# A change to a kernel

A Trainium2 kernel in Tile for eight cores. Each change is traced through the code before it is run; then its result is given, and at the end why.

## The kernel

This version passes the check below. Lines that stand in the diff are not repeated here, as marked.

~~~python
# ... lines 1 to 3 stand in the diff
F32 = mybir.dt.float32
U16 = mybir.dt.uint16
A = mybir.ActivationFunctionType
OP = mybir.AluOpType
# ... lines 8 to 103 stand in the diff
            V.tensor_copy(dst, pt[:])
# ... lines 105 to 188 stand in the diff
                Kv = K[:].rearrange("p f (n two h) -> p f n two h", two=2, h=h)
                Av = Ah.rearrange("p f (n two) -> p f n two", two=2)
# ... lines 191 to 266 stand in the diff
            ms = sm.tile([128, 4], F32, name="ms", tag="ms")
# ... lines 268 to 276 stand in the diff
                        T.matmul(p[:, i2], oT[:, hf, i * 128:(i + 1) * 128], wo1g[:, hf], start=hf == 0, stop=hf == 1)
# ... lines 278 to 335 stand in the diff
                        T.matmul(p[:, i2], r1[:, k, i * 128:(i + 1) * 128], wu2[:, k], start=k == 0, stop=k == 1)
                for i2 in range(2):
                    i = j * 2 + i2
                    st = sm.tile([128, 6], F32, name="st2", tag="stx")
# ... lines 340 to 354 stand in the diff
            lg = sm.tile([128, 4, 8], F32, name="lg", tag="lg")
            lt = sm.tile([128, 4, 8], F32, name="lt", tag="lt")
            t8 = sm.tile([128, 4, 8], F32, name="t8", tag="t8")
            ex = sm.tile([128, 4, 8], F32, name="ex", tag="ex")
            mk = sm.tile([128, 4, 8], F32, name="mk", tag="mk")
            sd = sm.tile([128, 4], F32, name="sd", tag="sd")
            w = sm.tile([128, 4, 8], F32, name="w", tag="w")
            wb = sm.tile([128, 4, 8], BF, name="wb", tag="wb")
            V.tensor_tensor(lg[:], pl[:], gtb[:].unsqueeze(1).to_broadcast([128, 4, 8]), OP.add)
            V.tensor_tensor(lt[:], lg[:], tie[:].unsqueeze(1).to_broadcast([128, 4, 8]), OP.add)
            for i in range(4):
                V.max(t8[:, i], lt[:, i])
            V.tensor_tensor(ex[:], lg[:], t8[:, :, 0:1].to_broadcast([128, 4, 8]), OP.subtract)
            S.activation(ex[:], ex[:], A.Exp)
            V.tensor_reduce(sd[:], ex[:], X, OP.add)
            V.reciprocal(sd[:], sd[:])
            V.tensor_tensor(mk[:], lt[:], t8[:, :, 1:2].to_broadcast([128, 4, 8]), OP.is_ge)
# ... lines 372 to 405 stand in the diff
                            T.matmul(p[:, i2], hT[:, k, i * 128:(i + 1) * 128], w2[:, e, k], start=k == 0, stop=k == 3)
# ... lines 407 to 427 stand in the diff
~~~

## The check

Each version is built for the chip and then run in the instruction-level simulator with its race detector on. The run must end, and the outputs must be finite and agree with the reference within bounds. A version can fail by a data race, a semaphore race, a deadlock, NaN or inf, wrong values, a read of memory that it has not written, or a refusal by the build. The simulator fills memory that was never written with NaN and refuses most reads of bytes that still belong to an earlier tile. Tile gives a tile its slot at its first write; tiles of one tag take their slots in the order in which the code first writes them, while other ready work may be reordered; a deadlock over slots is found when the kernel is built. The race detector takes semaphore waits and drains, with what follows from them, as order. Queue order serves between TensorE's matmuls and transposes, except in the row-tile case below; on another engine it does not order a compute instruction's write after an earlier compute instruction's read, whatever the distance. It also counts as data races, when nothing orders them, two engines on one PSUM bank and 32-partition quadrant, reads included; two matmuls from different row tiles of one tiling mode into one bank and quadrant; and two Pool instructions in which different Q7 cores both read or both write the same 16 partitions, the cores being counted from each operand's start partition. A wait on an engine's compute instruction covers its earlier compute instructions. Most reads of SBUF or PSUM bytes last written under another tensor's name are refused, padding included.

## Change 1, to the kernel above

~~~diff
--- before.py
+++ after.py
@@ -1,3 +1,4 @@
+import contextlib
 import numpy as np
 from concourse import mybir
 BF = mybir.dt.bfloat16
@@ -8,96 +9,113 @@
 X = mybir.AxisListType.X
 C_Q = 0.5 * 32 ** -0.5
 LN_EPS = 1e-5
-LEVELS = (1, 2, 4, 8, 16)
 def input_shard_spec():
     s = (("core_a", "core_b", "hbm"), None, None)
     return {"x": s, "ctx_1024": s}
 def level_masks():
     s = np.arange(32)[:, None]
     t = np.arange(32)[None, :]
-    ms = [s == t]
-    for h in LEVELS:
-        ms.append((s // (2 * h) == t // (2 * h)) & ((s // h) % 2 == 0) & ((t // h) % 2 == 1))
-    m = np.stack(ms, axis=1).astype(np.uint16)
-    return np.tile(m, (4, 1, 1))
+    def lev(h):
+        return (s // (2 * h) == t // (2 * h)) & ((s // h) % 2 == 0) & ((t // h) % 2 == 1)
+    ms = [s == t, lev(1), lev(2), lev(4) | lev(8) | lev(16)]
+    return np.tile(np.stack(ms, axis=1).astype(np.uint16), (4, 1, 1))
 def kernel(tc, ins, outs):
     nc = tc.nc
     V, S, G, T = nc.vector, nc.scalar, nc.gpsimd, nc.tensor
     out = outs[0]
-    import contextlib
     with contextlib.ExitStack() as es:
         cst = es.enter_context(tc.sbuf_pool(name="cst", bufs=1))
         wk = es.enter_context(tc.sbuf_pool(name="wk", bufs=2))
         sm = es.enter_context(tc.sbuf_pool(name="sm", bufs=4))
-        mst = contextlib.ExitStack()
-        mid = mst.enter_context(tc.sbuf_pool(name="mid", bufs=1))
-        psA = es.enter_context(tc.psum_pool(name="psA", bufs=4))
-        psS = es.enter_context(tc.psum_pool(name="psS", bufs=2))
-        def bank(shape, dt=F32):
-            return psA.tile(shape, dt, name="pA", tag="pA")
-        def bank2(shape, dt=F32):
-            return psS.tile(shape, dt, name="pS", tag="pS")
+        ps = es.enter_context(tc.psum_pool(name="ps", bufs=1))
+        glst = contextlib.ExitStack()
+        gl = glst.enter_context(tc.sbuf_pool(name="gl", bufs=1))
+        NB = {"g": 4, "s": 2, "o": 2}
+        def bank(tag, shape, dt=F32):
+            return ps.tile(shape, dt, name="p" + tag, tag="p" + tag, bufs=NB[tag])
+        def merge(*streams):
+            live = [[0.0, i, g] for i, g in enumerate(streams)]
+            while live:
+                live.sort(key=lambda u: (u[0], u[1]))
+                try:
+                    live[0][0] = next(live[0][2])
+                except StopIteration:
+                    live.pop(0)
         xt = cst.tile([128, 8, 256], BF, name="xt", tag="xt")
         ct = cst.tile([128, 8, 256], BF, name="ct", tag="ct")
-        nc.sync.dma_start(out=xt[:], in_=ins["x"].rearrange("b (i p) d -> p (b i) d", p=128))
         wq1 = cst.tile([128, 2, 256], BF, name="wq1")
         wf1 = cst.tile([128, 2, 256], BF, name="wf1")
         wi1 = cst.tile([128, 2, 256], BF, name="wi1")
         wo1 = cst.tile([128, 2, 256], BF, name="wo1")
-        for t, n in ((wq1, "L0_attn_Wq"), (wf1, "L0_attn_Wf"), (wi1, "L0_attn_Wi"), (wo1, "L0_attn_Wo")):
-            nc.scalar.dma_start(out=t[:], in_=ins[n].rearrange("(k p) n -> p k n", p=128))
-        ident = cst.tile([128, 128], BF, name="ident")
-        idt = nc.inline_tensor(np.eye(128, dtype=np.float32), name="identf")
-        nc.gpsimd.dma_start(out=ident[:], in_=idt[:])
-        mask = cst.tile([128, 6, 32], U16, name="mask")
-        mt = nc.inline_tensor(level_masks().reshape(128, 192), name="lmask")
-        nc.gpsimd.dma_start(out=mask[:].rearrange("p a b -> p (a b)"), in_=mt[:])
-        nc.sync.dma_start(out=ct[:], in_=ins["ctx_1024"].rearrange("b (i p) d -> p (b i) d", p=128))
-        wkv = mid.tile([128, 2, 2048], BF, name="wkv")
-        nc.sync.dma_start(out=wkv[:], in_=ins["L0_xattn_w_kv"].rearrange("(k p) n -> p k n", p=128))
-        gw = cst.tile([128, 2], BF, name="gw")
-        nc.gpsimd.dma_start(out=gw[:], in_=ins["L0_attn_g_weight"].rearrange("(k p) -> p k", p=128))
-        wq2 = mid.tile([128, 2, 1024], BF, name="wq2")
-        nc.sync.dma_start(out=wq2[:], in_=ins["L0_xattn_w_q"].rearrange("(k p) n -> p k n", p=128))
-        wu1 = mid.tile([128, 8, 256], BF, name="wu1")
-        nc.sync.dma_start(out=wu1[:], in_=ins["L0_xattn_w_out1"].rearrange("(k p) n -> p k n", p=128))
-        wu2 = mid.tile([128, 2, 256], BF, name="wu2")
-        nc.sync.dma_start(out=wu2[:], in_=ins["L0_xattn_w_out2"].rearrange("(k p) n -> p k n", p=128))
-        gam = cst.tile([128, 256], BF, name="gam")
-        nc.gpsimd.dma_start(out=gam[:], in_=ins["L0_xattn_gamma"][:].partition_broadcast(128))
-        gtw = cst.tile([128, 2, 8], BF, name="gtw")
-        nc.gpsimd.dma_start(out=gtw[:], in_=ins["L0_ffn_gate_w"].rearrange("(k p) n -> p k n", p=128))
-        gtb = cst.tile([128, 8], BF, name="gtb")
-        nc.gpsimd.dma_start(out=gtb[:], in_=ins["L0_ffn_gate_b"][:].partition_broadcast(128))
-        b1r = cst.tile([32, 128], BF, name="b1r")
-        nc.gpsimd.dma_start(out=b1r[:], in_=ins["L0_ffn_b1"].rearrange("e (m p) -> (e m) p", p=128))
-        b2r = cst.tile([8, 256], BF, name="b2r")
-        nc.gpsimd.dma_start(out=b2r[:], in_=ins["L0_ffn_b2"][:, :])
+        wkv = gl.tile([128, 2, 2048], BF, name="wkv")
+        wq2 = cst.tile([128, 2, 1024], BF, name="wq2")
+        wu1 = cst.tile([128, 8, 256], BF, name="wu1")
+        wu2 = cst.tile([128, 2, 256], BF, name="wu2")
         w1 = cst.tile([128, 8, 2, 512], BF, name="w1")
         w2 = cst.tile([128, 8, 4, 256], BF, name="w2")
+        gw = cst.tile([128, 2], BF, name="gw")
+        gam = cst.tile([128, 256], BF, name="gam")
+        gtw = cst.tile([128, 2, 8], BF, name="gtw")
+        gtb = cst.tile([128, 8], BF, name="gtb")
+        b1r = cst.tile([32, 128], BF, name="b1r")
+        b2r = cst.tile([8, 256], BF, name="b2r")
+        mask = cst.tile([128, 4, 32], U16, name="mask")
+        mt = nc.inline_tensor(level_masks().reshape(128, 128), name="lmask")
+        def wload(eng, t, n):
+            eng.dma_start(out=t[:], in_=ins[n].rearrange("(k p) n -> p k n", p=128))
+        xs = ins["x"].rearrange("b (i p) d -> p (b i) d", p=128)
+        nc.sync.dma_start(out=xt[:, 0:4], in_=xs[:, 0:4])
+        wload(nc.scalar, wf1, "L0_attn_Wf")
+        wload(nc.scalar, wq1, "L0_attn_Wq")
+        wload(nc.sync, wi1, "L0_attn_Wi")
+        nc.sync.dma_start(out=mask[:].rearrange("p a b -> p (a b)"), in_=mt[:])
+        cs = ins["ctx_1024"].rearrange("b (i p) d -> p (b i) d", p=128)
+        nc.sync.dma_start(out=ct[:, 0:4], in_=cs[:, 0:4])
+        wload(nc.sync, wkv, "L0_xattn_w_kv")
+        nc.sync.dma_start(out=ct[:, 4:8], in_=cs[:, 4:8])
+        wload(nc.sync, wo1, "L0_attn_Wo")
+        nc.sync.dma_start(out=gw[:], in_=ins["L0_attn_g_weight"].rearrange("(k p) -> p k", p=128))
+        nc.sync.dma_start(out=xt[:, 4:8], in_=xs[:, 4:8])
+        wload(nc.sync, wq2, "L0_xattn_w_q")
+        wload(nc.sync, wu1, "L0_xattn_w_out1")
+        wload(nc.sync, wu2, "L0_xattn_w_out2")
+        nc.sync.dma_start(out=gam[:], in_=ins["L0_xattn_gamma"][:].partition_broadcast(128))
+        wload(nc.sync, gtw, "L0_ffn_gate_w")
+        nc.sync.dma_start(out=gtb[:], in_=ins["L0_ffn_gate_b"][:].partition_broadcast(128))
+        nc.sync.dma_start(out=b1r[:], in_=ins["L0_ffn_b1"].rearrange("e (m p) -> (e m) p", p=128))
+        nc.sync.dma_start(out=b2r[:], in_=ins["L0_ffn_b2"][:, :])
         for e in range(8):
             nc.sync.dma_start(out=w1[:, e], in_=ins["L0_ffn_w1"][e].rearrange("(k p) n -> p k n", p=128))
             nc.sync.dma_start(out=w2[:, e], in_=ins["L0_ffn_w2"][e].rearrange("(k p) n -> p k n", p=128))
+        ident = cst.tile([128, 128], BF, name="ident")
+        G.memset(ident[:], 0.0)
+        G.affine_select(out=ident[:], in_=ident[:], compare_op=OP.not_equal, fill=1.0, base=0, pattern=[[-1, 128]], channel_multiplier=1)
         ones = cst.tile([128, 1], BF, name="ones")
-        V.memset(ones[:], 1.0)
+        G.memset(ones[:], 1.0)
         mhalf = cst.tile([128, 8], F32, name="mhalf")
         G.memset(mhalf[:], -0.5)
         tie = cst.tile([128, 8], F32, name="tie")
         for e in range(8):
             G.memset(tie[:, e:e + 1], -e * 2.0 ** -22)
+        V2 = [cst.tile([128, 4, 16, 65], BF, name=f"V2{g}") for g in range(2)]
+        for g in range(2):
+            G.memset(V2[g][:, :, :, 64:65], 1.0)
+        kT = [cst.tile([128, 8, 512], BF, name=f"kT{g}") for g in range(2)]
+        ATf = gl.tile([128, 4, 8, 128], BF, name="ATf")
         gwf = cst.tile([128, 2], F32, name="gwf")
-        V.tensor_copy(gwf[:], gw[:])
         wo1g = cst.tile([128, 2, 256], BF, name="wo1g")
-        for k in range(2):
-            V.tensor_scalar(wo1g[:, k], wo1[:, k], gwf[:, k:k + 1], None, OP.mult)
-        pb = bank([128, 32], BF)
-        T.transpose(pb[:], b1r[:], ident[0:32, 0:32])
         b1c = cst.tile([128, 32], F32, name="b1c")
-        V.tensor_copy(b1c[:], pb[:])
+        def late_consts():
+            V.tensor_copy(gwf[:], gw[:])
+            for k in range(2):
+                V.tensor_scalar(wo1g[:, k], wo1[:, k], gwf[:, k:k + 1], None, OP.mult)
+            pb = bank("o", [128, 32], BF)
+            T.transpose(pb[:], b1r[:], ident[0:32, 0:32])
+            V.tensor_copy(b1c[:], pb[:])
         def rstd_of(dst, src, n):
             G.tensor_tensor(dst, src, mhalf[:, 0:n], OP.pow)
-        def transposed(src, dst, tt0, ntt):
-            pt = bank([128, 2, ntt * 128], BF)
+        def transposed(tag, src, dst, tt0, ntt, eng=None):
+            pt = bank(tag, [128, 2, ntt * 128], BF)
             for cb in range(2):
                 for i in range(ntt):
                     T.transpose(pt[:, cb, i * 128:(i + 1) * 128], src[:, tt0 + i, cb * 128:(cb + 1) * 128], ident[:])
@@ -105,84 +123,87 @@
         x1 = cst.tile([128, 8, 256], BF, name="x1")
         x2 = cst.tile([128, 8, 256], BF, name="x2", tag="xt")
         mine = cst.tile([128, 8, 256], BF, name="mine", tag="ct")
-        ATf = [mid.tile([128, 4, 8, 128], BF, name=f"ATf{g}") for g in range(2)]
-        for g in range(2):
-            G.memset(ATf[g][:], 0.0)
-        V2 = [mid.tile([128, 4, 16, 65], BF, name=f"V2{g}") for g in range(2)]
-        for g in range(2):
-            G.memset(V2[g][:, :, :, 64:65], 1.0)
-        kT = [mid.tile([128, 8, 512], BF, name=f"kT{g}") for g in range(2)]
-        def layernorm_to(dst, y, g, tag):
-            mv = sm.tile([128, 4, 2], F32, name="mv", tag="mv" + tag)
-            for i in range(4):
+        def layernorm_to(dst, y, tag, n=4):
+            mv = sm.tile([128, n, 2], F32, name="mv", tag="mv" + tag)
+            for i in range(n):
                 st = sm.tile([128, 6], F32, name="st", tag="st" + tag)
-                V.bn_stats(st[:], y[:, i])
+                V.bn_stats(st[:], y(i))
                 V.bn_aggr(mv[:, i], st[:])
-            ve = sm.tile([128, 4], F32, name="ve", tag="ve" + tag)
+            ve = sm.tile([128, n], F32, name="ve", tag="ve" + tag)
             V.tensor_scalar(ve[:], mv[:, :, 1], LN_EPS, None, OP.add)
-            rs = sm.tile([128, 4], F32, name="rs", tag="rs" + tag)
-            rstd_of(rs[:], ve[:], 4)
-            for i in range(4):
-                V.tensor_scalar(dst(i), y[:, i], mv[:, i, 0:1], rs[:, i:i + 1], OP.subtract, OP.mult)
+            rs = sm.tile([128, n], F32, name="rs", tag="rs" + tag)
+            rstd_of(rs[:], ve[:], n)
+            for i in range(n):
+                V.tensor_scalar(dst(i), y(i), mv[:, i, 0:1], rs[:, i:i + 1], OP.subtract, OP.mult)
         def kv_proj(g):
             cT = wk.tile([128, 2, 512], BF, name="cT", tag="xT", bufs=3)
-            transposed(ct, cT[:], g * 4, 4)
+            transposed("o", ct, cT[:], g * 4, 4)
             for hp in range(8):
-                p = bank([128, 512])
+                p = bank("s", [128, 512])
                 for k in range(2):
                     T.matmul(p[:], wkv[:, k, hp * 128:(hp + 1) * 128], cT[:, k], start=k == 0, stop=k == 1)
                 S.copy(kT[g][:, hp], p[:])
+                yield (hp + 1) / 16
             for tt in range(4):
                 for n in range(2):
-                    p = bank([128, 8, 64])
+                    p = bank("s", [128, 8, 64])
                     for k in range(2):
                         T.matmul(p[:].rearrange("p a b -> p (a b)"), cT[:, k, tt * 128:(tt + 1) * 128],
                                  wkv[:, k, 1024 + n * 512:1024 + (n + 1) * 512], start=k == 0, stop=k == 1)
                     S.copy(V2[g][:, tt, n * 8:(n + 1) * 8, 0:64], p[:])
+                    yield (9 + tt * 2 + n) / 16
         def gla(g):
+            N = 22
             xT = wk.tile([128, 2, 512], BF, name="xT", tag="xT", bufs=3)
-            transposed(xt, xT[:], g * 4, 4)
-            Q = wk.tile([128, 2, 512], BF, name="Q", tag="Q")
-            K = wk.tile([128, 2, 512], BF, name="K", tag="K")
-            a = wk.tile([128, 2, 512], F32, name="a", tag="a", bufs=1)
-            v = wk.tile([128, 4, 256], BF, name="v", tag="v")
+            transposed("o", xt, xT[:], g * 4, 4)
+            Q = gl.tile([128, 2, 512], BF, name="Q", tag="Q", bufs=2)
+            K = gl.tile([128, 2, 512], BF, name="K", tag="K", bufs=2)
+            a = gl.tile([128, 2, 512], F32, name="a", tag="a")
+            v = gl.tile([128, 4, 256], BF, name="v", tag="v", bufs=2)
             for hf in range(2):
-                p = bank([128, 512])
+                p = bank("g", [128, 512])
                 for k in range(2):
                     T.matmul(p[:], wf1[:, k, hf * 128:(hf + 1) * 128], xT[:, k], start=k == 0, stop=k == 1)
-                th = wk.tile([128, 512], F32, name="th", tag="th", bufs=2)
+                th = gl.tile([128, 512], F32, name="th", tag="th", bufs=2)
                 S.activation(th[:], p[:], A.Tanh, scale=0.5)
                 G.tensor_scalar(a[:, hf], th[:], 0.5, 0.5, OP.mult, OP.add)
                 V.tensor_scalar(K[:, hf], th[:], -0.5, 0.5, OP.mult, OP.add)
-                p = bank([128, 512])
+                p = bank("g", [128, 512])
                 for k in range(2):
                     T.matmul(p[:], wq1[:, k, hf * 128:(hf + 1) * 128], xT[:, k], start=k == 0, stop=k == 1)
-                tq = wk.tile([128, 512], F32, name="tq", tag="th", bufs=2)
+                tq = gl.tile([128, 512], F32, name="tq", tag="th", bufs=2)
                 S.activation(tq[:], p[:], A.Tanh, scale=0.5)
                 V.scalar_tensor_tensor(Q[:, hf], tq[:], 1.0, p[:], OP.add, OP.mult)
+                yield (1 + hf) / N
             for t2 in range(2):
-                p = bank([128, 2, 256])
+                p = bank("o", [128, 2, 256])
                 for j in range(2):
                     tt = t2 * 2 + j
                     for k in range(2):
                         T.matmul(p[:, j], xT[:, k, tt * 128:(tt + 1) * 128], wi1[:, k], start=k == 0, stop=k == 1)
                 S.copy(v[:, t2 * 2:t2 * 2 + 2], p[:])
-            AT32 = wk.tile([128, 4, 8, 32], BF, name="AT32", tag="AT32")
+            yield 3 / N
+            AT32 = gl.tile([128, 4, 8, 32], BF, name="AT32", tag="AT32", bufs=2)
             G.memset(AT32[:], 0.0)
+            if g == 0:
+                G.memset(ATf[:], 0.0)
             def idx(b, hf, i):
                 return (b * 2 + hf) * 2 + i
-            def small_level(li):
-                for hd in range(4):
-                    r = slice(hd * 32, hd * 32 + 32)
-                    p = bank([128, 8, 32])
-                    for b in range(2):
-                        for hf in range(2):
-                            for i in range(2):
-                                for c in range(4):
-                                    t0 = b * 256 + i * 128 + c * 32
-                                    T.matmul(p[c * 32:c * 32 + 32, idx(b, hf, i)], K[r, hf, t0:t0 + 32], Q[r, hf, t0:t0 + 32],
-                                             start=True, stop=True, tile_position=(hd * 32, c * 32))
-                    V.copy_predicated(AT32[:, hd], mask[:, li].unsqueeze(1).to_broadcast([128, 8, 32]), p[:])
+            BHI = [(b, hf, i) for b in range(2) for hf in range(2) for i in range(2)]
+            def pairs(p, hd, h):
+                r = slice(hd * 32, hd * 32 + 32)
+                for b, hf, i in BHI:
+                    for c in range(4):
+                        t0 = b * 256 + i * 128 + c * 32
+                        if h <= 4:
+                            blocks = [(32, 0, 32)]
+                        else:
+                            blocks = [(j * 2 * h + h, j * 2 * h + h, j * 2 * h + 2 * h) for j in range(32 // (2 * h))]
+                        for m, ta, tb in blocks:
+                            T.matmul(p[c * 32:c * 32 + m, idx(b, hf, i), ta:tb], K[r, hf, t0:t0 + m], Q[r, hf, t0 + ta:t0 + tb],
+                                     start=True, stop=True, tile_position=(hd * 32, c * 32))
+            def put(p, hd, li):
+                V.copy_predicated(AT32[:, hd], mask[:, li].unsqueeze(1).to_broadcast([128, 8, 32]), p[:])
             def update(h, Ah):
                 n = 512 // (2 * h)
                 Qv = Q[:].rearrange("p f (n two h) -> p f n two h", two=2, h=h)
@@ -191,76 +212,99 @@
                 for hf in range(2):
                     V.tensor_tensor(Qv[:, hf, :, 1], Qv[:, hf, :, 1], Av[:, hf, :, 0].unsqueeze(2).to_broadcast([128, n, h]), OP.mult)
                     G.tensor_tensor(Kv[:, hf, :, 0], Kv[:, hf, :, 0], Av[:, hf, :, 1].unsqueeze(2).to_broadcast([128, n, h]), OP.mult)
-                A2 = wk.tile([128, 2, n], F32, name="A2", tag=f"A{h}", bufs=1)
+                if h == 64:
+                    return None
+                A2 = gl.tile([128, 2, n], F32, name="A2", tag=f"A{h}")
                 G.tensor_tensor(A2[:], Av[:, :, :, 0], Av[:, :, :, 1], OP.mult)
                 return A2[:]
-            small_level(0)
+            def plain(h, li):
+                for hd in range(4):
+                    p = bank("g", [128, 8, 32])
+                    pairs(p, hd, h)
+                    put(p, hd, li)
+            plain(0, 0)
+            yield 4 / N
             V.tensor_tensor(Q[:], Q[:], a[:], OP.mult)
-            Ah = a[:]
-            for li, h in enumerate(LEVELS):
-                small_level(li + 1)
-                Ah = update(h, Ah)
+            yield 5 / N
+            plain(1, 1)
+            yield 6 / N
+            Ah = update(1, a[:])
+            yield 7 / N
+            plain(2, 2)
+            yield 8 / N
+            Ah = update(2, Ah)
+            yield 9 / N
+            pg = [bank("g", [128, 8, 32]) for _ in range(4)]
+            for hd in range(4):
+                pairs(pg[hd], hd, 4)
+            Ah = update(4, Ah)
+            yield 10 / N
+            for hd in range(4):
+                pairs(pg[hd], hd, 8)
+            Ah = update(8, Ah)
+            yield 11 / N
+            for hd in range(4):
+                pairs(pg[hd], hd, 16)
+                put(pg[hd], hd, 3)
+            Ah = update(16, Ah)
+            yield 12 / N
             for c in range(4):
                 r = slice(c * 32, c * 32 + 32)
-                V.tensor_copy(ATf[g][r, :, :, c * 32:c * 32 + 32], AT32[r])
+                V.tensor_copy(ATf[r, :, :, c * 32:c * 32 + 32], AT32[r])
+            yield 13 / N
             for hd in range(4):
                 r = slice(hd * 32, hd * 32 + 32)
-                p = bank([128, 8, 32])
-                for b in range(2):
-                    for hf in range(2):
-                        for i in range(2):
-                            for c in (0, 2):
-                                t0 = b * 256 + i * 128 + c * 32
-                                T.matmul(p[c * 32:c * 32 + 32, idx(b, hf, i)], K[r, hf, t0:t0 + 32], Q[r, hf, t0 + 32:t0 + 64],
-                                         start=True, stop=True, tile_position=(hd * 32, c * 32))
+                p = bank("g", [128, 8, 32])
+                for b, hf, i in BHI:
+                    for c in (0, 2):
+                        t0 = b * 256 + i * 128 + c * 32
+                        T.matmul(p[c * 32:c * 32 + 32, idx(b, hf, i)], K[r, hf, t0:t0 + 32], Q[r, hf, t0 + 32:t0 + 64],
+                                 start=True, stop=True, tile_position=(hd * 32, c * 32))
                 for c in (0, 2):
                     r = slice(c * 32, c * 32 + 32)
-                    S.copy(ATf[g][r, hd, :, (c + 1) * 32:(c + 2) * 32], p[r])
+                    S.copy(ATf[r, hd, :, (c + 1) * 32:(c + 2) * 32], p[r])
             Ah = update(32, Ah)
+            yield 14 / N
             for hd in range(4):
                 r = slice(hd * 32, hd * 32 + 32)
-                p = bank([64, 8, 64])
-                for b in range(2):
-                    for hf in range(2):
-                        for i in range(2):
-                            t0 = b * 256 + i * 128
-                            T.matmul(p[:, idx(b, hf, i)], K[r, hf, t0:t0 + 64], Q[r, hf, t0 + 64:t0 + 128],
-                                     start=True, stop=True, tile_position=(hd * 32, 0))
-                S.copy(ATf[g][0:64, hd, :, 64:128], p[:])
-            Ah = update(64, Ah)
-            AT128 = wk.tile([128, 4, 4, 128], BF, name="AT128", tag="AT128", bufs=1)
+                p = bank("g", [64, 8, 64])
+                for b, hf, i in BHI:
+                    t0 = b * 256 + i * 128
+                    T.matmul(p[:, idx(b, hf, i)], K[r, hf, t0:t0 + 64], Q[r, hf, t0 + 64:t0 + 128],
+                             start=True, stop=True, tile_position=(hd * 32, 0))
+                S.copy(ATf[0:64, hd, :, 64:128], p[:])
+            update(64, Ah)
+            yield 15 / N
+            if g == 0:
+                late_consts()
+            AT128 = gl.tile([128, 4, 4, 128], BF, name="AT128", tag="AT128")
             for hd in range(4):
                 r = slice(hd * 32, hd * 32 + 32)
-                p = bank([128, 4, 128])
+                p = bank("g", [128, 4, 128])
                 for b in range(2):
                     for hf in range(2):
                         t0 = b * 256
                         T.matmul(p[:, b * 2 + hf], K[r, hf, t0:t0 + 128], Q[r, hf, t0 + 128:t0 + 256],
                                  start=True, stop=True, tile_position=(hd * 32, 0))
                 S.copy(AT128[:, hd], p[:])
-            oT = wk.tile([128, 2, 512], BF, name="oT", tag="oT", bufs=1)
-            oq = wk.tile([128, 2, 512], BF, name="oq", tag="oq", bufs=1)
+            yield 16 / N
+            oT = gl.tile([128, 2, 512], BF, name="oT", tag="oT")
+            oq = gl.tile([128, 2, 512], BF, name="oq", tag="oq")
             for hf in range(2):
-                p = bank([128, 2, 256])
-                for b in range(2):
+                p = bank("g", [128, 2, 256])
+                def av(b, lo, hi, vt, rhs, start, stop):
                     for hd in range(4):
                         c0 = hf * 128 + hd * 32
-                        r = slice(hd * 32, hd * 32 + 32)
-                        T.matmul(p[r, b, 0:128], v[:, b * 2, c0:c0 + 32], ATf[g][:, hd, idx(b, hf, 0)], start=True, stop=True,
+                        T.matmul(p[hd * 32:hd * 32 + 32, b, lo:hi], v[:, vt, c0:c0 + 32], rhs(hd), start=start, stop=stop,
                                  tile_position=(0, hd * 32))
-                    for hd in range(4):
-                        c0 = hf * 128 + hd * 32
-                        r = slice(hd * 32, hd * 32 + 32)
-                        T.matmul(p[r, b, 128:256], v[:, b * 2 + 1, c0:c0 + 32], ATf[g][:, hd, idx(b, hf, 1)], start=True, stop=False,
-                                 tile_position=(0, hd * 32))
-                    for hd in range(4):
-                        c0 = hf * 128 + hd * 32
-                        r = slice(hd * 32, hd * 32 + 32)
-                        T.matmul(p[r, b, 128:256], v[:, b * 2, c0:c0 + 32], AT128[:, hd, b * 2 + hf], start=False, stop=True,
-                                 tile_position=(0, hd * 32))
+                for b in range(2):
+                    av(b, 0, 128, b * 2, lambda hd: ATf[:, hd, idx(b, hf, 0)], True, True)
+                    av(b, 128, 256, b * 2 + 1, lambda hd: ATf[:, hd, idx(b, hf, 1)], True, False)
+                    av(b, 128, 256, b * 2, lambda hd: AT128[:, hd, b * 2 + hf], False, True)
                 S.activation(oq[:, hf], p[:].rearrange("p a b -> p (a b)"), A.Square)
-                S.copy(oT[:, hf], p[:].rearrange("p a b -> p (a b)"))
-            pss = bank([128, 4])
+                V.tensor_copy(oT[:, hf], p[:].rearrange("p a b -> p (a b)"))
+                yield (17 + hf) / N
+            pss = bank("g", [128, 4])
             for i in range(4):
                 for hf in range(2):
                     T.matmul(pss[:, i:i + 1], oq[:, hf, i * 128:(i + 1) * 128], ones[:], start=hf == 0, stop=hf == 1)
@@ -268,9 +312,9 @@
             V.tensor_scalar(ms[:], pss[:], 1.0 / 256, 1e-5 / C_Q ** 2, OP.mult, OP.add)
             rr = sm.tile([128, 4], F32, name="rr", tag="rr")
             rstd_of(rr[:], ms[:], 4)
-            y = wk.tile([128, 4, 256], F32, name="y1", tag="y", bufs=1)
+            y = wk.tile([128, 4, 256], F32, name="y1", tag="y", bufs=2)
             for j in range(2):
-                p = bank([128, 2, 256])
+                p = bank("g", [128, 2, 256])
                 for i2 in range(2):
                     i = j * 2 + i2
                     for hf in range(2):
@@ -278,58 +322,70 @@
                 for i2 in range(2):
                     i = j * 2 + i2
                     V.scalar_tensor_tensor(y[:, i], p[:, i2], rr[:, i:i + 1], xt[:, g * 4 + i], OP.mult, OP.add)
-            layernorm_to(lambda i: x1[:, g * 4 + i], y, g, "1")
+                yield (20 + j) / N
+            layernorm_to(lambda i: x1[:, g * 4 + i], lambda i: y[:, i], "1")
+            yield 1.0
         def xattn(g):
+            N = 8 + 32 + 6
+            done = 0
             xT = wk.tile([128, 2, 512], BF, name="x1T", tag="xT", bufs=3)
-            transposed(x1, xT[:], g * 4, 4)
+            transposed("o", x1, xT[:], g * 4, 4)
             qT = wk.tile([128, 8, 512], BF, name="qT", tag="qT", bufs=1)
             for hp in range(8):
-                p = bank([128, 512])
+                p = bank("s", [128, 512])
                 for k in range(2):
                     T.matmul(p[:], wq2[:, k, hp * 128:(hp + 1) * 128], xT[:, k], start=k == 0, stop=k == 1)
                 V.tensor_copy(qT[:, hp], p[:])
+                done += 1
+                yield done / N
             aT = wk.tile([128, 8, 512], BF, name="aT", tag="aT", bufs=1)
             for b in range(2):
-                att = wk.tile([128, 2, 16, 64], BF, name="att", tag="att", bufs=1)
+                att = wk.tile([128, 2, 16, 64], BF, name="att", tag="att", bufs=2)
                 for hq in range(4):
-                    po = [bank([128, 4, 65]) for _ in range(2)]
+                    po = [bank("o", [128, 4, 65]) for _ in range(2)]
                     for h2 in range(2):
                         hp = hq * 2 + h2
-                        p = bank2([128, 2, 2, 256])
+                        pp = [bank("s", [128, 2, 256]) for _ in range(2)]
                         for jt in range(2):
                             for e in range(2):
                                 r = slice(e * 64, e * 64 + 64)
-                                T.matmul(p[:, e, jt], kT[g][r, hp, b * 256 + jt * 128:b * 256 + jt * 128 + 128],
+                                T.matmul(pp[e][:, jt], kT[g][r, hp, b * 256 + jt * 128:b * 256 + jt * 128 + 128],
                                          qT[r, hp, b * 256:b * 256 + 256], start=True, stop=True)
-                        P = wk.tile([128, 2, 2, 256], BF, name="P", tag="P", bufs=2)
-                        S.activation(P[:], p[:], A.Exp, scale=0.125)
-                        for it in range(2):
-                            for e in range(2):
+                        P = []
+                        for e in range(2):
+                            P.append(wk.tile([128, 2, 256], BF, name="P", tag="P", bufs=4))
+                            S.activation(P[e][:], pp[e][:], A.Exp, scale=0.125)
+                        for e in range(2):
+                            for it in range(2):
                                 for jt in range(2):
-                                    T.matmul(po[it][:, h2 * 2 + e], P[:, e, jt, it * 128:it * 128 + 128],
+                                    T.matmul(po[it][:, h2 * 2 + e], P[e][:, jt, it * 128:it * 128 + 128],
                                              V2[g][:, b * 2 + jt, hp * 2 + e], start=jt == 0, stop=jt == 1)
+                        done += 2
+                        yield done / N
                     for it in range(2):
                         rc = sm.tile([128, 4], F32, name="rc", tag="rc")
                         V.reciprocal(rc[:], po[it][:, :, 64])
                         V.tensor_tensor(att[:, it, hq * 4:hq * 4 + 4], po[it][:, :, 0:64],
                                         rc[:].unsqueeze(2).to_broadcast([128, 4, 64]), OP.mult)
                 for it in range(2):
-                    pt = bank([128, 8, 128], BF)
+                    pt = bank("o", [128, 8, 128], BF)
                     for kb in range(8):
                         T.transpose(pt[:, kb], att[:, it, kb * 2:kb * 2 + 2].rearrange("p a b -> p (a b)"), ident[:])
                     V.tensor_copy(aT[:, :, (b * 2 + it) * 128:(b * 2 + it + 1) * 128], pt[:])
             r1 = wk.tile([128, 2, 512], BF, name="r1", tag="r1", bufs=1)
             for m in range(2):
-                p = bank([128, 512])
+                p = bank("s", [128, 512])
                 for k in range(8):
                     T.matmul(p[:], wu1[:, k, m * 128:(m + 1) * 128], aT[:, k], start=k == 0, stop=k == 7)
                 S.activation(r1[:, m], p[:], A.Relu)
-            y = wk.tile([128, 4, 256], F32, name="y2", tag="y", bufs=1)
+                done += 1
+                yield done / N
+            y = wk.tile([128, 4, 256], F32, name="y2", tag="y", bufs=2)
             mv = sm.tile([128, 4, 2], F32, name="mv2", tag="mvx")
             ve = sm.tile([128, 4], F32, name="ve2", tag="vex")
             rs = sm.tile([128, 4], F32, name="rs2", tag="rsx")
             for j in range(2):
-                p = bank([128, 2, 256])
+                p = bank("o", [128, 2, 256])
                 for i2 in range(2):
                     i = j * 2 + i2
                     for k in range(2):
@@ -340,15 +396,18 @@
                     V.bn_stats(st[:], p[:, i2])
                     V.bn_aggr(mv[:, i], st[:])
                     V.scalar_tensor_tensor(y[:, i], p[:, i2], mv[:, i, 0:1], gam[:], OP.subtract, OP.mult)
+                done += 1
+                yield done / N
             V.tensor_scalar(ve[:], mv[:, :, 1], 1e-5, None, OP.add)
             rstd_of(rs[:], ve[:], 4)
             for i in range(4):
                 V.scalar_tensor_tensor(y[:, i], y[:, i], rs[:, i:i + 1], x1[:, g * 4 + i], OP.mult, OP.add)
-            layernorm_to(lambda i: x2[:, g * 4 + i], y, g, "2")
+            layernorm_to(lambda i: x2[:, g * 4 + i], lambda i: y[:, i], "2")
+            yield 1.0
         def moe(g):
             xT = wk.tile([128, 2, 512], BF, name="x2T", tag="xT", bufs=3)
-            transposed(x2, xT[:], g * 4, 4)
-            pl = bank([128, 4, 8])
+            transposed("g", x2, xT[:], g * 4, 4)
+            pl = bank("g", [128, 4, 8])
             for i in range(4):
                 for k in range(2):
                     T.matmul(pl[:, i], xT[:, k, i * 128:(i + 1) * 128], gtw[:, k], start=k == 0, stop=k == 1)
@@ -372,34 +431,33 @@
             V.tensor_tensor(ex[:], ex[:], mk[:], OP.mult)
             V.tensor_tensor(w[:], ex[:], sd[:].unsqueeze(2).to_broadcast([128, 4, 8]), OP.mult)
             V.tensor_copy(wb[:], w[:])
-            pw = bank([8, 4, 128], BF)
+            pw = bank("g", [8, 4, 128], BF)
             for i in range(4):
                 T.transpose(pw[:, i], wb[:, i], ident[:])
             wT = sm.tile([8, 4, 128], BF, name="wT", tag="wT")
             V.tensor_copy(wT[:], pw[:])
-            acc = wk.tile([128, 4, 256], F32, name="acc", tag="y", bufs=1)
+            yield 0.05
+            acc = wk.tile([128, 4, 256], F32, name="acc", tag="y", bufs=2)
             for j in range(2):
-                p = bank([128, 2, 256])
+                p = bank("g", [128, 2, 256])
                 for i2 in range(2):
                     T.matmul(p[:, i2], wT[:, j * 2 + i2], b2r[:], start=True, stop=True)
                 V.tensor_tensor(acc[:, j * 2:j * 2 + 2], p[:], x2[:, g * 4 + j * 2:g * 4 + j * 2 + 2], OP.add)
+            yield 0.08
             for e in range(8):
                 hT = wk.tile([128, 4, 512], BF, name="hT", tag="hT")
-                for m2 in range(2):
-                    p = bank2([128, 2, 512])
-                    for mm in range(2):
-                        m = m2 * 2 + mm
-                        for k in range(2):
-                            T.matmul(p[:, mm], w1[:, e, k, m * 128:(m + 1) * 128], xT[:, k], start=k == 0, stop=k == 1)
-                    for mm in range(2):
-                        m = m2 * 2 + mm
-                        bias = b1c[:, e * 4 + m:e * 4 + m + 1]
-                        if m in (0, 1, 2):
-                            S.activation(hT[:, m], p[:, mm], A.Relu, bias=bias)
-                        else:
-                            V.tensor_scalar(hT[:, m], p[:, mm], bias, 0.0, OP.add, OP.max)
+                for m in range(4):
+                    p = bank("g", [128, 512])
+                    for k in range(2):
+                        T.matmul(p[:], w1[:, e, k, m * 128:(m + 1) * 128], xT[:, k], start=k == 0, stop=k == 1)
+                    bias = b1c[:, e * 4 + m:e * 4 + m + 1]
+                    if m != 3:
+                        S.activation(hT[:, m], p[:], A.Relu, bias=bias)
+                    else:
+                        V.tensor_scalar(hT[:, m], p[:], bias, 0.0, OP.add, OP.max)
+                    yield 0.08 + 0.9 * (e * 6 + m + 1) / 48
                 for j in range(2):
-                    p = bank([128, 2, 256])
+                    p = bank("g", [128, 2, 256])
                     for i2 in range(2):
                         i = j * 2 + i2
                         for k in range(4):
@@ -407,21 +465,32 @@
                     for i2 in range(2):
                         i = j * 2 + i2
                         V.scalar_tensor_tensor(acc[:, i], p[:, i2], w[:, i, e:e + 1], acc[:, i], OP.mult, OP.add)
-            layernorm_to(lambda i: mine[:, g * 4 + i], acc, g, "3")
-        kv_proj(0)
-        gla(0)
-        gla(1)
-        kv_proj(1)
-        xattn(0)
-        xattn(1)
-        moe(0)
-        moe(1)
-        mst.close()
+                    if e == 7:
+                        t0 = g * 4 + j * 2
+                        layernorm_to(lambda i: mine[:, t0 + i], lambda i: acc[:, j * 2 + i], "3", n=2)
+                    yield 0.08 + 0.9 * (e * 6 + 5 + j) / 48
+        merge(gla(0), kv_proj(0))
+        merge(xattn(0), gla(1), kv_proj(1))
+        glst.close()
+        merge(xattn(1), moe(0))
         evp = es.enter_context(tc.sbuf_pool(name="evp", bufs=1))
-        every = evp.tile([128, 8, 2048], BF, name="every")
-        with tc.collective(replica_groups=[list(range(8))], shared_outs=[every[:]], sems=1) as cc:
-            (recv,) = cc.sems
-            cc.remote_dma_broadcast_einops(every[:], mine[:].rearrange("p a b -> p (a b)"), remote_sem=recv, repeat="R p f -> S p R f")
-            cc.wait_inc(recv, 16, acquire=[every[:]])
-        nc.sync.dma_start(out=out.rearrange("(r b) (i p) d -> p r (b i) d", r=8, p=128),
-                          in_=every[:].rearrange("p r (t d) -> p r t d", d=256))
+        every = [evp.tile([128, 8, 512], BF, name=f"every{q}") for q in range(4)]
+        ov = out.rearrange("(r b) (i p) d -> p r (b i) d", r=8, p=128)
+        with tc.collective(replica_groups=[list(range(8))], shared_outs=[t[:] for t in every], sems=4) as cc:
+            def ship(q):
+                src = mine[:, q * 2:q * 2 + 2].rearrange("p a b -> p (a b)")
+                cc.remote_dma_broadcast_einops(every[q][:], src, remote_sem=cc.sems[q], repeat="R p f -> S p R f")
+            def land(q):
+                cc.wait_inc(cc.sems[q], 16, acquire=[every[q][:]])
+                for t in range(2):
+                    eng = nc.sync if t else nc.scalar
+                    eng.dma_start(out=ov[:, :, q * 2 + t], in_=every[q][:, :, t * 256:(t + 1) * 256])
+            ship(0)
+            ship(1)
+            land(0)
+            land(1)
+            merge(moe(1))
+            ship(2)
+            ship(3)
+            land(2)
+            land(3)
~~~

### Trace

1. Hunks in order.
 (a) Masks shrink from six levels to four; `mask` is [128,4,32].
 (b) Pools: `mid` goes; `gl` (SBUF) is opened last; PSUM becomes tags g, s, o with 4, 2, 2 slots; `merge` is new.
 (c) Loads split and moved to sync/scalar; `ident` is built on GpSimd; `late_consts` is new.
 (d) `V2`, `kT` move to `cst`; a single `ATf`; `layernorm_to` takes a callable and `n`.
 (e) `kv_proj`, `gla` become generators; levels 4, 8, 16 share `pg`; the `oT` copy moves to Vector.
 (f) `xattn`: `pp` and `P` split by e; `att` and `y` get two buffers.
 (g) `moe`: tag g, per-m tiles, early layernorm with n=2.
 (h) Tail: four `every` tiles, four semaphores, `moe(1)` between the ships.

2. Masks. Is each mask entry's PSUM element from the right level? h=4 writes whole 32x32 blocks. h=8 gives blocks (8,8,16) and (24,24,32): rows 0-7 into columns 8-15, rows 0-23 into columns 24-31. h=16 gives (16,16,32): rows 0-15 into columns 16-31.
 Level-4 entries are (0-3,4-7), (8-11,12-15), (16-19,20-23), (24-27,28-31); no later block covers these rows and columns together. Level-8 entries (0-7,8-15) and (16-23,24-31) are outside rows 0-15 by columns 16-31. The extra rows 0-15 of the second h=8 block are rewritten by h=16. The union mask therefore picks the right values. The updates still run 1, 2, 4, 8, 16 between the same levels.

3. Do the `start=True` overwrites lose data? Each product is a complete group. The Trainium skill says that `first_mm` clears bits over bank and quadrant and leaves the other bytes; no matmul in `pairs` accumulates. For row tiles, `pg[hd]` is written only from row `hd*32`, and four heads use four g banks, so no two row tiles share a bank. Later slot users wait for the release, which covers the Vector read.

4. `ATf` is zeroed only under `if g == 0`. Does group 1 meet stale cells? Written cells are the four diagonal blocks, blocks (0,1) and (2,3), and rows 0-63 by columns 64-127. All are whole-block rewrites in group 1; `AT32` is zeroed for each group. The other cells stay zero. Overwrites after group 0's matmul reads are in one tile, so dependencies are tracked. Closed.

5. Loads. HWDGE cannot cast. The destinations `gw`, `gam`, `gtw`, `gtb`, `b1r`, `b2r` are BF. Could their sources be float32, GpSimd having cast them? `x` and the big weights already went by sync into BF tiles, so those are bf16; and `gw` was loaded as BF only to be widened to `gwf`, which suggests a bf16 source. The dtype itself is not printed, so a small risk stays. `mask` is uint16 on both sides. `ident`, the one visible float32 cast, is now built on chip: value p-j, not_equal keeps 0, else 1.0, the identity.

6. Producers. `wo1g` and `b1c` are written in `late_consts` after stage 15 of `gla(0)`, before `wo1g` is used in stages 20-21 and before any `moe`. `x1` first half comes from `gla(0)`, before `xattn(0)`. `V2` ones are set before its first read.

7. SBUF bytes per partition, 32-byte padding. `cst`: six 4096 units (xt, ct, four first weights together, wq2, wu1, x1) 24576; wu2 and wo1g 2048; w1, w2 32768; V2 16640; kT 16384; small ones 2144; total 94560. `wk`: xT 6144, y 8192, qT 8192, aT 8192, att 8192, P 4096, r1 2048, hT 8192: 53248. `gl`: wkv and ATf 16384; Q, K, a, th, v, AT32, AT128 28672; A tiles 4032; oT, oq 4096: 53184. `sm`: 2496 by 4, 9984. Sum 210976 against about 212,800. The old version's sum by the same count is about 211100, so this fits. Afterwards `evp` needs 32768 in place of `gl`.

8. PSUM: 4+2+2 is eight banks. Largest tiles: [128,2,512] BF 2048 bytes, [64,8,64] F32 2048, po 1040. Each fits one bank.

9. Slot deadlock. `po` takes both o slots and there is a yield while they are held; another stream asking for o, with its s tiles ahead of xattn's, could close a cycle. Does one ask? Run `merge(xattn(0), gla(1), kv_proj(1))`. Start: xattn to 1/46, gla transposes (o) to 1/22, kv transposes (o) to 1/16. Then xattn 2/46, 3/46; gla 2/22; kv .125; xattn 4/46, 5/46; gla at .0909 takes its `t2` tiles (o) to .136; xattn 6/46; kv .1875; xattn 7/46; gla to .182; xattn 8/46. The first `po` comes after that. gla's later tiles are g only (`late_consts` runs only for g=0), and kv's are s only. No o request falls inside a `po` lifetime. In the last merge `moe` uses g only.

10. Other shared tags. xT: three users in the wide merge, three slots. y: two streams at most, two slots. `pg` holds all four g slots, and gla is g's only user there. x2 shares the slot of xt: N is 46 but the count ends at 44, so xattn waits at 44/46=.956; gla's last xt read is issued going from 20/22=.909 to 21/22=.954, before x2 is written. `mine` takes ct's slot after `kv_proj(1)`. The pairs of `pp` take two s slots and kv's s tiles free themselves on a ScalarE copy.

11. Banks and engines. `S.activation(oq...)` and `V.tensor_copy(oT...)` now read one bank from two engines. Tile serializes same-bank pairs of two engines within a tensor, so the reads are ordered. `pp[0]` and `pp[1]` keep the row tiles 0 and 64 in separate banks. In `po`, each column's jt pair finishes before the next start in that bank, so no open group loses its bits.

12. `moe` layernorm: `acc[:, j*2+i]` for i in 0-1, destinations `g*4+j*2+i`; the lambdas run at once, so j is right. Columns j=0 and j=1 are final at e=7. Relu split keeps m=3 on Vector.

13. Tail. `ship(q)` sends mine columns 2q, 2q+1 (512 elements) to `every[q]` [128,8,512]; `land(q)` waits 16 on its own semaphore, one broadcast per semaphore as before. q=0,1 come from `moe(0)`; `moe(1)` writes columns 4-7, disjoint from the bytes in flight. All cores ship 0 and 1 before landing them, so no circular wait shows. Output index q*2+t matches. The collective's internals are not printed.

14. Weighing: the riskiest new access is the three-level overwrite in `pg`, closed by the block list and the union mask; next is the o-slot hold across yields, closed by the merge order. No certain fault is found; the residue is input dtypes on sync and the collective's handling of `moe(1)` inside its scope. The forecast is a pass.

Verdict before the run: it passes the check (chance of passing: 77 in 100).

### Result

The version passed the check.

## Why change 1 passed

A near version read memory that it had not written, or went out of bounds:

~~~text
concourse.bass_interp.WorkerFailure: Worker process crashed during simulation: 1 (exit code 1), 2 (exit code 1), 3 (exit code 1), 4 (exit code 1), 5 (exit code 1), 6 (exit code 1), 7 (exit code 1), 8 (exit code 1)
Worker 1 raised RuntimeError: Attempt to read data for sbuf tensor wo1g_189 (id: 35) accessed memory that's uninitialized
(The other workers' errors are in this exception's `raised`, and on stderr.)
~~~

From that version to this one:

~~~diff
--- before.py
+++ after.py
@@ -276,4 +276,6 @@
             update(64, Ah)
             yield 15 / N
+            if g == 0:
+                late_consts()
             AT128 = gl.tile([128, 4, 4, 128], BF, name="AT128", tag="AT128")
             for hd in range(4):
@@ -469,5 +471,4 @@
                     yield 0.08 + 0.9 * (e * 6 + 5 + j) / 48
         merge(gla(0), kv_proj(0))
-        late_consts()
         merge(xattn(0), gla(1), kv_proj(1))
         glst.close()
~~~

The easiest break is the first read of `wo1g`. The change moves its only writer, `V.tensor_scalar(wo1g[:, k], wo1[:, k], gwf[:, k:k + 1], None, OP.mult)`, into `late_consts()`, and the only read is in `gla`: `T.matmul(p[:, i2], oT[:, hf, i * 128:(i + 1) * 128], wo1g[:, hf], ...)`. `merge(gla(0), kv_proj(0))` runs `gla(0)` to its end before any later top-level statement is issued. The call must therefore not stand after that merge; here it stands inside `gla(0)`. `if g == 0:` with `late_consts()` after `yield 15 / N` puts the write before the loop that ends in `yield (20 + j) / N`.

The near version called `late_consts()` after that merge. Its message, "sbuf tensor wo1g_189 (id: 35) accessed memory that's uninitialized", names the tensor but not the reader; the matmul above is the only one in the code, so it is that read. The two differing places move just this call.

The deciding rule is in the check's statement and the message: memory never written may as a rule not be read by a matmul. Tile orders only what the code issues, so a later write cannot serve an earlier read. The kernel before the change wrote `wo1g` at top level, ahead of every `gla` call. `b1c`, the helper's other result, was safe in both versions, since `moe` comes later.

On a chip. No chip run of this version is shown, and a pass in the simulator leaves that open.

The trace in hindsight. The forecast was right. Step 6 decided it: it places the `wo1g` write after stage 15 and its use in stages 20-21, which is the order the near version broke. Step 14 ranked the `pg` overwrite and the o-slot hold as riskier; no run shown tests those by removing their protection.

The byte totals (94560, 53248, 53184, 9984; 210976 of about 212,800), the merge order and the count of 44 out of 46 recompute as stated.

The pass settles the open doubt of step 5, the input dtypes on sync and scalar loads, and that of step 13, the collective with `moe(1)` inside its scope, as far as this check reaches. Step 13 rested on collective code that is not printed.

To carry over. When constant preparation moves into a helper and its consumers become generators drained by `merge`, check that the helper is called before the consuming yield step, not merely before the next merge.
